# A change to a kernel

A Trainium2 kernel in raw Bass. Each change is traced through the code before it is run; then its result is given, and at the end why.

## The inputs

From the reference program:

~~~python
kernel_name = 'mk_hybrid_d1_jaxref_r8_e87bd2'
~~~

The reference program's inputs, by name, type and shape:

~~~text
L0_attn_a_hidden_state: float32 [1, 1024, 512]
L0_attn_a_wq: float32 [512, 512]
L0_attn_a_bq: float32 [512]
L0_attn_a_wk: float32 [512, 128]
L0_attn_a_bk: float32 [128]
L0_attn_a_wv: float32 [512, 128]
L0_attn_a_bv: float32 [128]
L0_attn_a_wo: float32 [512, 512]
L0_attn_a_bo: float32 [512]
L0_attn_b_scales_q: float32 [4, 4096]
L0_attn_b_scales_k: float32 [4, 1024]
L0_attn_b_scales_v: float32 [4, 1024]
L0_attn_b_scales_o: float32 [32, 512]
L0_attn_b_qw_q: int32 [512, 4096]
L0_attn_b_qw_k: int32 [512, 1024]
L0_attn_b_qw_v: int32 [512, 1024]
L0_attn_b_qw_o: int32 [4096, 512]
L0_ffn_W_base: float32 [512, 512]
L0_ffn_b_base: float32 [512]
L0_ffn_W_router: float32 [8, 512]
L0_ffn_A: float32 [8, 16, 512]
L0_ffn_B: float32 [8, 512, 16]
~~~

## The kernel

This version passes the check below. Parts that the changes do not touch are left out, as marked.

~~~python
from contextlib import ExitStack
import numpy as np
import concourse.bass as bass
from concourse import mybir
P = 128
S = 1024
D = 512
T = S // P
KC = D // P
HALF = S // 2
NH = 32
G = 8
R = NH // G
HD = D // NH
K_PART = (0, 0, 1, 0, 1, 2)
Q_PART = (0, 1, 0, 2, 1, 0)
STACK = HD * len(K_PART)
NEG = 3
KT = S // P
MM = R * (HALF // P) * 2
PTS = 4
VW = 32
TURN_AT = 4
ROWS_AT = (13, 18)
RING = 3
ITEMS = MM + 3
def max_at(k):
    return k + (k >= 4) + (k >= 12) + (k >= 16)
MAX_OF = {max_at(k): k for k in range(MM)}
BW = R * P + 2 * P
BH = R + 1
SC_B = float(P) ** -0.5
ZERO = 8.0
NE = 8
RANK = 16
ER = NE * RANK
SCALING = 2.0
EPS = 1e-5
PSCALE = 2.0 ** 15
XSCALE = 2.0 ** 10
WSCALE = 2.0 ** 12
HEADROOM = 2.0 ** 3
STAGES = 4
CHUNKS = KC + R
FW = KC * D + KC * NE + KC * ER + 2 * D
HALF_D = P // 2
F32 = mybir.dt.float32
F32R = mybir.dt.float32r
F16 = mybir.dt.float16
BF16 = mybir.dt.bfloat16
I32 = mybir.dt.int32
U32 = mybir.dt.uint32
ALU = mybir.AluOpType
ACT = mybir.ActivationFunctionType
AX = mybir.AxisListType
ds = bass.ds
def build(nc, x_d, wq_d, bq_d, wk_d, bk_d, wv_d, bv_d, wo_d, bo_d,
# ... lines 58 to 62 left out
    with ExitStack() as ctx:
        def sb(name, shape, dt=F32):
            return ctx.enter_context(nc.sbuf_tensor(name, shape, dt))
        def sem(name):
            return ctx.enter_context(nc.semaphore(name))
# ... lines 68 to 76 left out
        rti = sb("rti", [P, 2, NE], U32)
        rts = sb("rts", [P, 8, 2])
        top = sb("top", [P, 2])
        tops = sb("tops", [P, 4, G])
        factors = sb("factors", [P, G, 2])
        factor = sb("factor", [P, 2, 2])
        def ffn_weights(block):
            parts, at = [], 0
            for n in (KC * D, KC * (NE + ER), D, D):
                parts.append(block[:, at:at + n])
                at += n
            wbT_, raT_ = (w.rearrange("p (k n) -> p k n", k=KC) for w in parts[0:2])
            return wbT_, raT_, parts[2], parts[3]
        wbT, raT, bT, bb = ffn_weights(fw[:])
        wrT, aT = raT[:, :, 0:NE], raT[:, :, NE:]
        def scoped(mem, name, shape, dt=F32):
            return mem.enter_context(nc.sbuf_tensor(name, shape, dt))
# ... lines 94 to 147 left out
        QK_BANK = (2, 4, 6, 4, 6)
        SEL_BANK = (0, 2, 4, 4, 4)
        xTw = proj[:].rearrange("p (k n) -> p k n", k=KC)
        xTh_il, xTl_il = (w[:].rearrange("p k (b n f) -> p k b f n", n=P, f=2) for w in (xTh, xTl))
        def norm_views(at):
            return (at[:, 0:6 * T].rearrange("p (t n) -> p t n", n=6),
                    at[:, 6 * T:8 * T].rearrange("p (t n) -> p t n", n=2),
                    at[:, 8 * T:14 * T].rearrange("p (n t) -> p n t", t=T))
        def pairs(at):
            return at.rearrange("p (b j n) -> p b j n", b=2, j=2)
# ... lines 158 to 166 left out
        def turn_bank(phase, t):
            if phase == 2 and t >= T // 2:
                return 4 + t % 2
            if phase == 3 and t < T // 2:
                return 6 + t % 2
            return t % 2
        BASE = (6, 7, 4, 5)
        def v_slot(t, par):
            return t if t > 1 else t + T * par
        def score_bank(t, h):
            return (0, 2, 1, 3)[h] if t < T // 2 else 2 * (h % 2)
        def k_slot(t, par):
            return T - t if par else t
        ps = ctx.enter_context(nc.psum_tensor("ps", [P, 8, 512], F32))
        scratch = nc.dram_tensor("scratch", (5, 3, P, S), BF16, kind="Internal").ap()
        sp_n = nc.dram_tensor("sp_n", (KC, G, BW), F32, kind="Internal").ap()
        so_n = nc.dram_tensor("so_n", (NH, D), F32, kind="Internal").ap()
        top_d = nc.dram_tensor("top_d", (4, G), F32, kind="Internal").ap()
        by_group = "c (g n) -> g c n"
        SCALES = tuple(zip((0, 32, 64, 96), (KC * D, KC * P, KC * P, R * D),
                           (sq_d.rearrange(by_group, g=G), sk_d.rearrange(by_group, g=G), sv_d.rearrange(by_group, g=G),
                            so_d.rearrange("(g c) n -> g c n", g=G)),
                           (sp_n[:, :, 0:R * P].rearrange("c g n -> g c n"),
                            sp_n[:, :, R * P:R * P + P].rearrange("c g n -> g c n"),
                            sp_n[:, :, R * P + P:].rearrange("c g n -> g c n"),
# ... lines 192 to 206 left out
        s_xt = sem("s_xt")
# ... lines 208 to 220 left out
        s_we = sem("s_we")
# ... lines 222 to 244 left out
        s_fx = sem("s_fx")
# ... lines 246 to 250 left out
        s_wh = sem("s_wh")
        s_wlp = sem("s_wlp")
        s_xl = sem("s_xl")
        s_dq = sem("s_dq")
# ... lines 255 to 276 left out
        s_pvb = sem("s_pvb")
        s_ch_b = sem("s_ctx_hi")
        s_cx = sem("s_ctx_lo")
        s_ql = sem("s_qk_lo")
        s_op = sem("s_op")
        s_xo = sem("s_xo")
        def flat(bank, n):
            return ps[:, bank:bank + 2, :].rearrange("p b n -> p (b n)")[:, 0:n]
        def before(g, t, k):
            return (g, t - k) if t >= k else (g - 1, t - k + T)
        def after(g, t):
            return (g, t + 1) if t < T - 1 else (g + 1, 0)
        def exists(g, t):
            return not (isinstance(g, int) and g < 0)
        def steps(step):
            for g in range(G):
                for t in range(T):
                    step(g, t, g % 2)
        block = ctx.enter_context(nc.Block())
        @block.sync
        def _(sp):
# ... lines 298 to 346 left out
            def load_chunk(g, c):
                if c < KC:
                    for c0, w, w_d in ((0, R * P, qq_d), (R * P, P, qk_d), (R * P + P, P, qv_d)):
                        sp.dma_start(st[:, c % STAGES, c0:c0 + w].bitcast(I32),
                                     w_d[c * P:(c + 1) * P, ds(g * w, w)]).then_inc(s_wl[c], 16)
                    sp.dma_start(scale[:, c % 2, :],
                                 sp_n[c:c + 1, ds(g, 1), :].rearrange("o g n -> (o g n)").partition_broadcast(P)).then_inc(s_wl[c], 16)
                else:
                    h = c - KC
                    sp.dma_start(st[:, c % STAGES, 0:D].bitcast(I32), qo_d[ds(g * (R * P) + h * P, P), :]).then_inc(s_wl[c], 16)
                    sp.dma_start(scale[:, c % 2, 0:D],
                                 so_n[ds(g * R + h, 1), :].rearrange("o n -> (o n)").partition_broadcast(P)).then_inc(s_wl[c], 16)
            load_chunk(0, 0)
            load_chunk(0, 1)
            def natural(b):
                sp.wait_ge(s_fx, 2 * b + 2)
                for n in (2 * b, 2 * b + 1):
                    for f in range(2):
                        sp.dma_start(xnat[f:P:2, n, :],
                                     x[HALF // 8 * (n % 2):HALF // 8 * (n % 2) + HALF // 8, 2 * b + f, :]
                                     ).then_inc(s_nat[b], 16)
            for c in range(2, CHUNKS):
                sp.wait_ge(s_dq, c - 1)
                if c >= STAGES:
                    sp.wait_ge(s_wlp, c - STAGES + 1)
                load_chunk(0, c)
                if c in (3, 5, 7):
# ... lines 374 to 396 left out
        def _(pool):
# ... lines 398 to 435 left out
            def add_base_bias(buf, phase, bias):
                for t in range(T):
                    pool.wait_ge(s_xh, T * phase + t + 1)
                    pool.tensor_tensor(buf[:, t, :], buf[:, t, :], bias, ALU.add).then_inc(s_xb, 1)
            add_base_bias(x, 1, bb)
            def rope_add(v):
                pool.wait_ge(s_rope, v * 3 + 3)
                pool.tensor_tensor(rc1, rc1, rc2, ALU.add).then_inc(s_rpa, 1)
            def low_part(g, c, par):
                pool.wait_ge(s_wh, g * CHUNKS + c + 1)
                if c < KC:
                    pool.tensor_tensor(wl[:, par, c, :], st[:, c % STAGES, :], wh[:, par, c, :],
                                       ALU.subtract).then_inc(s_wlp, 1)
                else:
                    pool.tensor_tensor(wol[:, par, c - KC, :], st[:, c % STAGES, 0:D], woh[:, par, c - KC, :],
                                       ALU.subtract).then_inc(s_wlp, 1)
            def step(g, t, par):
                last = isinstance(g, int) and g == G - 1
                if not (last and t == T - 1):
                    rope_add(g * T + t + 1)
                if not last:
                    low_part(g + 1, t, 1 - par)
            for c in range(CHUNKS):
                low_part(0, c, 0)
            rope_add(0)
            steps(step)
            pool.wait_ge(s_lo, G * T * R)
            add_base_bias(xnat, 3, bb)
        @block.scalar
        def _(act):
            def root(phase, half):
                nrm = norms[phase][2]
                c = slice(half * T // 2, (half + 1) * T // 2)
                act.wait_ge(s_st, 2 * phase + half + 1)
                nc.scalar.activation(nrm[:, 1, c], nrm[:, 0, c], ACT.Sqrt).then_inc(s_sq, 1)
            def tokens(phase, *tiles):
                for t in tiles:
                    c = slice(t * P, (t + 1) * P)
                    dst = (xT[:, :, c], xTw[:, :, c], xTh_il[:, :, t // 2, t % 2, :], xT[:, :, c])[phase]
                    act.wait_ge(s_lntr, T * phase + t + 1)
                    nc.scalar.activation(dst, ps[:, turn_bank(phase, t), :].rearrange("p (k n) -> p k n", k=KC),
                                         ACT.Copy, scale=XSCALE if phase == 2 else 1.0).then_inc(s_xt, 1)
            root(0, 0)
            tokens(0, 0, 1, 2, 3)
            root(0, 1)
            tokens(0, 4, 5, 6, 7)
            act.wait_ge(s_wqkv, 16 * 6)
            def q_high(n, j):
                b = QK_BANK[n]
                act.wait_ge(s_qk, n + 1)
                if n >= 1:
                    act.wait_ge(s_r1, n)
# ... lines 488 to 497 left out
            def stacked(i):
                act.wait_ge(s_sel, i + 1)
                dst = ks[0:STACK, 0, :] if i == 0 else qs[0:STACK, i - 1, :]
                nc.scalar.activation(dst.rearrange("p (b n) -> p b n", b=2), ps[0:STACK, SEL_BANK[i]:SEL_BANK[i] + 2, :],
                                     ACT.Copy).then_inc(s_sva, 1)
# ... lines 503 to 518 left out
            def o_copy(u):
                act.wait_ge(s_pv, u * KT + KT)
                nc.scalar.activation(osb[:], ps[:, 3, :], ACT.Copy).then_inc(s_ob, 1)
# ... lines 522 to 545 left out
            def high_part(g, c, par):
                act.wait_ge(s_dq, g * CHUNKS + c + 1)
                if c < KC:
                    nc.scalar.activation(wh[:, par, c, :], st[:, c % STAGES, :], ACT.Copy).then_inc(s_wh, 1)
                else:
                    nc.scalar.activation(woh[:, par, c - KC, :], st[:, c % STAGES, 0:D], ACT.Copy).then_inc(s_wh, 1)
            def gate(q, p):
                act.wait_ge(s_fd, q * (T // 2) + p + 1)
                nc.scalar.activation(rts[:, 1, :], rts[:, 0, :], ACT.Exp).then_inc(s_fe, 1)
            def hidden_turned(q, p):
                act.wait_ge(s_ft, q * (T // 2) + p + 1)
                nc.scalar.activation(hidT[:, p % 2].rearrange("p j n -> p (j n)"), ps[:, 2 + p % 2, 0:2 * P],
                                     ACT.Copy).then_inc(s_fc, 1)
# ... lines 559 to 582 left out
            def values(v, par, t):
                act.wait_ge(s_rope, v * 3 + 3)
                nc.scalar.activation(vh[:, v_slot(t, par), :], ps[:, 7, P:2 * P], ACT.Copy,
                                     scale=HEADROOM / (XSCALE * WSCALE)).then_inc(s_vb, 1)
            def turned(v, t, par):
                act.wait_ge(s_qkT, v + 1)
                nc.scalar.activation(qTh[:, t % 2].rearrange("p h n -> p (h n)"), ps[:, 6, :], ACT.Copy,
                                     scale=HEADROOM / (XSCALE * WSCALE)).then_inc(s_qke, 1)
                c = k_slot(t, par) * P
                nc.scalar.activation(kTh[:, c:c + P], ps[:, 7, 0:P], ACT.Copy,
                                     scale=HEADROOM / (XSCALE * WSCALE)).then_inc(s_qke, 1)
            def context_high(g, t):
                u = g * T + t
                if exists(*before(g, t, 1)):
                    act.wait_ge(s_op, u)
                act.wait_ge(s_pvb, u + 1)
                nc.scalar.activation(cTh[:].rearrange("p h n -> p (h n)"), ps[:, 5, :], ACT.Copy,
                                     scale=1.0 / PSCALE).then_inc(s_ch_b, 1)
            def step(g, t, par):
# ... lines 602 to 606 left out
                def exponentials(h):
                    if exists(*before(g, t, 1)) is False:
                        act.wait_ge(s_nat[h], 64)
                        act.wait_ge(s_xh, 2 * T + 2 * h + 2)
                    act.wait_ge(s_nb, u * R + h + 1)
                    nc.scalar.activation(pr[:, h, 0:n], flat(score_bank(t, h), n), ACT.Exp, bias=nmb[:, h:h + 1],
                                         scale=factor[:, par, 0:1], accum_out=den[:, h:h + 1]).then_inc(s_eb, 1)
                def high(h):
                    if h % 2 == 0:
                        act.wait_ge(s_rd, u * 2 + h // 2 + 1)
                    if exists(*before(g, t, 1)):
                        act.wait_ge(s_tp[h], u * 16)
                    nc.scalar.activation(hl[:, h, 0:n], pr[:, h, 0:n], ACT.Copy,
                                         scale=rden[:, h:h + 1]).then_inc(s_hi, 1)
# ... lines 621 to 632 left out
                    return
                values(u + 1, par if t < T - 1 else 1 - par, t2)
                high(0)
                high(1)
                if not last:
                    high_part(g + 1, t, 1 - par)
                turned(u + 1, t2, par if t < T - 1 else 1 - par)
                exponentials(2)
                exponentials(3)
                if exists(*before(g, t, 1)):
                    context_high(*before(g, t, 1))
                high(2)
                high(3)
# ... lines 646 to 650 left out
            tokens(2, 6, 7)
            steps(step)
            gate(1, 0)
            context_high(G - 1, T - 1)
            hidden_turned(1, 0)
            root(3, 1)
            tokens(3, 4, 5, 6, 7)
            gate(1, 1)
            for p in range(1, T // 2 - 1):
                hidden_turned(1, p)
                gate(1, p + 1)
            hidden_turned(1, T // 2 - 1)
        @block.vector
        def _(dve):
            links = [0]
            def link(ins):
                ins.then_inc(s_dve, 1)
                links[0] += 1
                dve.wait_ge(s_dve, links[0])
            def statistics(phase, src, *tiles):
                for t in tiles:
                    nc.vector.bn_stats(norms[phase][0][:, t, :], src[:, t, :]).then_inc(s_bn, 1)
            def variances(phase, half):
# ... lines 674 to 678 left out
                link(ins)
                nc.vector.tensor_scalar(nrm[:, 0, c], mv[:, c, 1], EPS, None, ALU.add).then_inc(s_st, 1)
            def scales(phase, half):
                if (phase, half) != (3, 0):
                    variances(phase, half)
                nrm = norms[phase][2]
                c = slice(half * T // 2, (half + 1) * T // 2)
                dve.wait_ge(s_sq, 2 * phase + half + 1)
                link(nc.vector.reciprocal(nrm[:, 2, c], nrm[:, 1, c]))
                link(nc.vector.tensor_tensor(nrm[:, 3, c], nrm[:, 2, c], nrm[:, 2, c], ALU.mult))
                link(nc.vector.tensor_tensor(nrm[:, 4, c], nrm[:, 3, c], nrm[:, 0, c], ALU.mult))
                link(nc.vector.tensor_scalar(nrm[:, 4, c], nrm[:, 4, c], -0.5, 1.5, ALU.mult, ALU.add))
                link(nc.vector.tensor_tensor(nrm[:, 5, c], nrm[:, 4, c], nrm[:, 2, c], ALU.mult))
            def normal(phase, src, *tiles):
                mv, nrm = norms[phase][1:3]
                slots = xhs[phase]
                for t in tiles:
                    i = T * phase + t
                    if t >= len(slots) or phase == 2:
                        dve.wait_ge(s_lntr, i - len(slots) + 1)
                    nc.vector.tensor_scalar(slots[t % len(slots)], src[:, t, :], mv[:, t, 0:1], nrm[:, 5, t:t + 1],
                                            ALU.subtract, ALU.mult).then_inc(s_xh, 1)
            dve.wait_ge(s_cst, 16)
            nc.vector.tensor_copy(identb[:], ident[:]).then_inc(s_idb, 1)
# ... lines 703 to 732 left out
            def normalise_scales():
                dve.wait_ge(s_sn, 16 * 4)
                for i, (r0, n, _, _) in enumerate(SCALES):
                    rows = slice(r0, r0 + G)
                    nc.vector.tensor_reduce(top[rows, 0:1], sn[rows, 0:n], AX.X, ALU.max,
                                            apply_absolute_value=True).then_inc(s_snn, 1)
                    dve.wait_ge(s_snn, 2 * i + 1)
                    link(nc.vector.tensor_scalar(top[rows, 0:1], top[rows, 0:1], 1e-30, None, ALU.max))
                    link(nc.vector.reciprocal(top[rows, 1:2], top[rows, 0:1]))
                    nc.vector.tensor_scalar(sn[rows, 0:n], sn[rows, 0:n], top[rows, 1:2], WSCALE,
                                            ALU.mult, ALU.mult).then_inc(s_snn, 1)
            def weight(n):
                dve.wait_ge(s_wt, n + 1)
                src = ps[:, 2 * (n % 2), :]
                if n < KC:
                    dst = wbT[:, n, :]
                elif n == KC:
                    dst, src = aT, src.rearrange("p (k n) -> p k n", k=KC)
                elif n == KC + 1:
                    dst = bT
                else:
                    dst, src = wrT, src[:, 0:KC * NE].rearrange("p (k n) -> p k n", k=KC)
                nc.vector.tensor_copy(dst, src).then_inc(s_we, 1)
            def maxima(u, f, k0, k1, bank):
                for k in range(k0, k1):
                    dve.wait_ge(s_mm, u * MM + k + 1)
                    nc.vector.tensor_reduce(mx[:, f, k // 2, k % 2:k % 2 + 1], ps[:, bank(k), :], AX.X,
                                            ALU.max).then_inc(s_mx, 1)
            def negate(u, f, first=False):
                dve.wait_ge(s_mx, u * MM + MM)
                if not first:
                    dve.wait_ge(s_rt, u * 2)
                nc.vector.tensor_reduce(nm[:, 0, :], mx[:, f], AX.X, ALU.max, negate=True).then_inc(s_ch, 1)
                dve.wait_ge(s_ch, u * 5 + 1)
                nc.vector.tensor_copy(mparts[:, :, 0], nm[:, 0, :]).then_inc(s_ch, 1)
                dve.wait_ge(s_ch, u * 5 + 2)
                nc.vector.tensor_tensor(nm[:, 1, :], nm[:, 0, :], mparts[:, :, 0], ALU.subtract).then_inc(s_ch, 1)
                dve.wait_ge(s_ch, u * 5 + 3)
                nc.vector.tensor_copy(mparts[:, :, 1], nm[:, 1, :]).then_inc(s_ch, 1)
                dve.wait_ge(s_ch, u * 5 + 4)
                nc.vector.tensor_tensor(mparts[:, :, 2], nm[:, 1, :], mparts[:, :, 1], ALU.subtract).then_inc(s_ch, 1)
# ... lines 774 to 782 left out
            def in_ring(k):
                return max_at(k) % RING
# ... lines 785 to 801 left out
                        maxima(u + 2, f, 4, MM, in_ring)
                    else:
                        if f == 0:
                            normalise_scales()
                        for n in (range(KC - 1), range(KC, KC + 3))[f]:
                            weight(n)
            maxima(0, 0, 0, MM, lambda k: k % RING)
            negate(0, 0, True)
            maxima(1, 1, 0, 20, lambda k: k % RING)
            values_in(0)
            maxima(1, 1, 20, 28, lambda k: k % RING)
            values_in(1)
            maxima(1, 1, 28, MM, lambda k: k % RING)
# ... lines 815 to 819 left out
            def attended(*tiles):
                for i in tiles:
                    dve.wait_ge(s_wom, i + 1)
                    dve.wait_ge(s_xb, i + 1)
                    nc.vector.tensor_tensor(x[:, i, :], x[:, i, :], ps[:, BASE[i % 4], :], ALU.add).then_inc(s_xa, 1)
                    dve.wait_ge(s_xa, i + 1)
                    statistics(1, x, i)
            def route(q, p):
                i = q * (T // 2) + p
                logits, top8 = rt8[:, 0], rt8[:, 1]
                hidden = ps[:, 2 + p % 2, 0:2 * (NE + ER)].rearrange("p (j n) -> p j n", j=2)
                if i >= 1:
                    dve.wait_ge(s_hw, i)
                dve.wait_ge(s_fh, i + 1)
                link(nc.vector.tensor_copy(logits, hidden[:, :, 0:NE]))
                for j in range(2):
                    ins = nc.vector.max(top8[:, j, :], logits[:, j, :])
                link(ins)
                nc.vector.tensor_tensor(rts[:, 0, :], top8[:, :, 1], top8[:, :, 0], ALU.subtract).then_inc(s_fd, 1)
                for j in range(2):
                    ins = nc.vector.max_index(rti[:, j, :], top8[:, j, :], logits[:, j, :])
                link(ins)
                ranks = rts[:, 4:6, :].rearrange("p j a -> p (j a)").rearrange("p (j a) -> p j a", j=2)
                shares = rts[:, 6:8, :].rearrange("p j a -> p (j a)").rearrange("p (j a) -> p j a", j=2)
                link(nc.vector.tensor_copy(ranks, rti[:, :, 0:2]))
                link(nc.vector.tensor_tensor(pick, iota8[:].rearrange("p (j a n) -> p j a n", j=1, a=1).broadcast_to([P, 2, 2, NE]),
                                             ranks.unsqueeze(3).broadcast_to([P, 2, 2, NE]), ALU.is_equal))
                dve.wait_ge(s_fe, i + 1)
                link(nc.vector.tensor_scalar(rts[:, 2, :], rts[:, 1, :], 1.0, 1.0 / SCALING, ALU.add, ALU.mult))
                link(nc.vector.reciprocal(shares[:, :, 0], rts[:, 2, :]))
                link(nc.vector.tensor_tensor(shares[:, :, 1], rts[:, 1, :], shares[:, :, 0], ALU.mult))
                link(nc.vector.tensor_tensor(pick, pick, shares.unsqueeze(3).broadcast_to([P, 2, 2, NE]), ALU.mult))
                link(nc.vector.tensor_tensor(logits, pick[:, :, 0, :], pick[:, :, 1, :], ALU.add))
                if p >= 2:
                    dve.wait_ge(s_ft, i - 1)
                for j in range(2):
                    ins = nc.vector.tensor_tensor(hid[:, p % 2, j, :].rearrange("p (e r) -> p e r", e=NE),
                                                  hidden[:, j, NE:].rearrange("p (e r) -> p e r", e=NE),
                                                  logits[:, j, :].unsqueeze(2).broadcast_to([P, NE, RANK]), ALU.mult)
                ins.then_inc(s_hw, 1)
            def dequantise(g, c):
                if c < KC:
                    dve.wait_ge(s_wl[c], g * 64 + 64)
                    w, sc = st[:, c % STAGES, :], scale[:, c % 2, :]
                else:
                    dve.wait_ge(s_wl[c], g * 32 + 32)
                    w, sc = st[:, c % STAGES, 0:D], scale[:, c % 2, 0:D]
                nc.vector.scalar_tensor_tensor(w, w.bitcast(I32), -ZERO, sc, ALU.add, ALU.mult).then_inc(s_dq, 1)
            def mixed(q, buf, *tiles):
                for t in tiles:
                    i = T * q + t
                    dve.wait_ge(s_fy, i + 1)
                    dve.wait_ge(s_xb, T * (q + 1) + t + 1)
                    nc.vector.tensor_tensor(buf[:, t, :], buf[:, t, :], ps[:, BASE[t % 4], :], ALU.add).then_inc(s_fx, 1)
                    if q == 0:
                        dve.wait_ge(s_fx, i + 1)
                        statistics(2, x, t)
            def low_tokens(*tiles):
                for t in tiles:
                    dve.wait_ge(s_xt, 2 * T + t + 1)
                    nc.vector.scalar_tensor_tensor(xTl_il[:, :, t // 2, t % 2, :],
                                                   ps[:, turn_bank(2, t), :].rearrange("p (k n) -> p k n", k=KC), XSCALE,
                                                   xTh_il[:, :, t // 2, t % 2, :], ALU.mult, ALU.subtract).then_inc(s_xl, 1)
            attended(0, 1, 2, 3)
            scales(1, 0)
# ... lines 885 to 893 left out
            dequantise(0, 0)
            dequantise(0, 1)
            route(0, 1)
            mixed(0, x, 0, 1)
            dequantise(0, 2)
            dequantise(0, 3)
            route(0, 2)
            mixed(0, x, 2, 3)
            scales(2, 0)
            normal(2, x, 0, 1, 2, 3)
            dequantise(0, 4)
            dequantise(0, 5)
            route(0, 3)
# ... lines 907 to 913 left out
            def values_low(v, par, t):
                dve.wait_ge(s_vb, v + 1)
                slot = v_slot(t, par)
                nc.vector.scalar_tensor_tensor(vl[:, slot, :], ps[:, 7, P:2 * P], HEADROOM / (XSCALE * WSCALE),
                                               vh[:, slot, :], ALU.mult, ALU.subtract).then_inc(s_vl, 1)
            def rope_cos(v, t):
                dve.wait_ge(s_pj, v + 1)
                if not (isinstance(v, int) and v == 0):
                    dve.wait_ge(s_qkT, v)
                nc.vector.tensor_tensor(rc1.rearrange("p (h a d) -> p h a d", h=BH, a=2),
                                        rotary_in().rearrange("p h (a d) -> p h a d", a=2),
                                        cos[:, t:t + 1, :].unsqueeze(2).broadcast_to([P, BH, 2, HALF_D]),
                                        ALU.mult).then_inc(s_rope, 1)
            def rotary_in():
                return ps[:, 6:8, :].rearrange("p b n -> p (b n)")[:, 0:BH * P].rearrange("p (h d) -> p h d", h=BH)
            def rope_sin(t):
                sn = sin[:, t:t + 1, :].broadcast_to([P, BH, HALF_D])
                o = rc2.rearrange("p (h d) -> p h d", h=BH)
                nc.vector.scalar_tensor_tensor(o[:, :, 0:HALF_D], rotary_in()[:, :, HALF_D:], -1.0, sn,
                                               ALU.mult, ALU.mult).then_inc(s_rope, 1)
                nc.vector.tensor_tensor(o[:, :, HALF_D:], rotary_in()[:, :, 0:HALF_D], sn, ALU.mult).then_inc(s_rope, 1)
            def maximum(u, h, n, par):
                dve.wait_ge(s_sc, u * R + h + 1)
                nc.vector.tensor_reduce(nmr[:, h:h + 1], flat(score_bank(n // P - 1, h), n), AX.X, ALU.max, negate=True).then_inc(s_mxb, 1)
                dve.wait_ge(s_mxb, u * R + h + 1)
                nc.vector.tensor_scalar(nmb[:, h:h + 1], nmr[:, h:h + 1], factor[:, par, 0:1], None,
                                        ALU.mult).then_inc(s_nb, 1)
            def group_factor(g, par):
                nc.vector.tensor_copy(factor[:, par, :], factors[:, ds(g, 1), :].rearrange("p o a -> p (o a)")).then_inc(s_fcr, 1)
            def invert(u, a):
                dve.wait_ge(s_eb, u * R + 2 * a + 2)
                nc.vector.tensor_scalar(rden[:, 2 * a:2 * a + 2], den[:, 2 * a:2 * a + 2], 1.0 / PSCALE, None,
                                        ALU.mult).then_inc(s_dn, 1)
                dve.wait_ge(s_dn, u * 2 + a + 1)
                nc.vector.reciprocal(rden[:, 2 * a:2 * a + 2], rden[:, 2 * a:2 * a + 2]).then_inc(s_rd, 1)
            def low(u, h, n):
                dve.wait_ge(s_hi, u * R + h + 1)
                nc.vector.scalar_tensor_tensor(hl[:, h, n:2 * n], pr[:, h, 0:n], rden[:, h:h + 1], hl[:, h, 0:n],
                                               ALU.mult, ALU.subtract).then_inc(s_lo, 1)
            def turned(v, t, par):
                dve.wait_ge(s_qke, v * 2 + 2)
                nc.vector.scalar_tensor_tensor(qTl[:, t % 2].rearrange("p h n -> p (h n)"), ps[:, 6, :],
                                               HEADROOM / (XSCALE * WSCALE), qTh[:, t % 2].rearrange("p h n -> p (h n)"),
                                               ALU.mult, ALU.subtract).then_inc(s_ql, 1)
                c = slice(k_slot(t, par) * P, (k_slot(t, par) + 1) * P)
                nc.vector.scalar_tensor_tensor(kTl[:, c], ps[:, 7, 0:P], HEADROOM / (XSCALE * WSCALE), kTh[:, c],
                                               ALU.mult, ALU.subtract).then_inc(s_ql, 1)
            def add(v, t, par):
                dve.wait_ge(s_op, v + 1)
                if isinstance(v, int) and v < T:
                    for b in (t // 2,) if t < 5 else (2, 3):
                        dve.wait_ge(s_nat[b], 64)
                nc.vector.scalar_tensor_tensor(xnat[:, t, :], ps[:, 4, :], factor[:, par, 1:2], xnat[:, t, :],
                                               ALU.mult, ALU.add).then_inc(s_xo, 1)
# ... lines 968 to 973 left out
            def step(g, t, par):
# ... lines 975 to 984 left out
                if end:
                    maximum(u, 0, n, par)
                    low(u - 1, 3, (one[1] + 1) * P)
                    maximum(u, 1, n, par)
                    maximum(u, 2, n, par)
                    invert(u, 0)
                    low(u, 0, n)
                    maximum(u, 3, n, par)
                    low(u, 1, n)
                    invert(u, 1)
                    low(u, 2, n)
                    low(u, 3, n)
                    add(u - 2, two[1], par)
                    context_low(*one)
                    final_statistics(two[1])
                    return
                maximum(u, 0, n, par)
                if exists(*one):
                    low(u - 1, 3, (one[1] + 1) * P)
                if not last:
                    dequantise(g + 1, t)
                rope_cos(u + 1, t2)
                rope_sin(t2)
                maximum(u, 1, n, par)
                invert(u, 0)
                values_low(u + 1, par if t < T - 1 else 1 - par, t2)
                if last and t == T - 2:
                    scales(3, 0)
# ... lines 1013 to 1032 left out
            def final_statistics(*tiles):
                for t in tiles:
                    dve.wait_ge(s_xo, (G - 1) * T + t + 1)
                    statistics(3, xnat, t)
# ... lines 1037 to 1058 left out
            add(G * T - 1, T - 1, (G - 1) % 2)
            final_statistics(T - 1)
            scales(3, 1)
            normal(3, xnat, 4, 5, 6, 7)
            for p in range(1, T // 2):
                route(1, p)
                mixed(1, xnat, 2 * p - 2, 2 * p - 1)
            mixed(1, xnat, T - 2, T - 1)
        @block.tensor
        def _(pe):
            mm = nc.tensor.matmul
            def tokens(phase, *tiles):
                slots = xhs[phase]
                for t in tiles:
                    i = T * phase + t
                    pe.wait_ge(s_xh, i + 1)
                    if i >= 2:
                        pe.wait_ge(s_xt, i - 1)
                    if phase == 2 and t in (4, 5):
                        pe.wait_ge(s_fx, t + 3)
                    elif phase == 2 and t >= 2:
                        pe.wait_ge(s_xl, t - 1)
                    elif phase == 3 and t < 2:
                        pe.wait_ge(s_ql, G * T * 2)
                    elif phase == 3 and t in (4, 5):
                        pe.wait_ge(s_eb, G * T * R)
                    for k in range(KC):
                        ins = nc.tensor.transpose(ps[:, turn_bank(phase, t), k * P:(k + 1) * P],
                                                  slots[t % len(slots)][:, k * P:(k + 1) * P], ident[:])
                    ins.then_inc(s_lntr, 1)
            def keep_busy(bank, src, w):
                mm(ps[:, bank, 0:w], ident[:], src[:, 0, 0:w], start=True, stop=True)
            pe.wait_ge(s_cst, 16)
            tokens(0, *range(T))
            pe.wait_ge(s_wqkv, 16 * 6)
            pe.wait_ge(s_xt, T)
            def project_a(n, c, k):
                if c == 0 and k == 0 and n == 3:
# ... lines 1097 to 1139 left out
            def weight(n):
                if n == 0:
                    pe.wait_ge(s_raw, 16)
                    pe.wait_ge(s_rw, 4 * G)
                if n >= 2:
                    pe.wait_ge(s_we, n - 1)
                if n == KC:
                    pe.wait_ge(s_rawa, 16 * (2 + KC))
                for k in range(KC):
                    if n < KC:
                        src, dst = raw[:, k, n * P:(n + 1) * P], ps[:, 2 * (n % 2), k * P:(k + 1) * P]
                    elif n == KC:
                        src, dst = raw[:, 0, k * P:(k + 1) * P], ps[:, 2 * (n % 2), k * P:(k + 1) * P]
                    elif n == KC + 1:
                        src, dst = raw[:, 2, k * P:(k + 1) * P], ps[:, 2 * (n % 2), k * P:(k + 1) * P]
                    else:
                        src, dst = raw[0:NE, 1, k * P:(k + 1) * P], ps[:, 2 * (n % 2), k * NE:(k + 1) * NE]
                    ins = nc.tensor.transpose(dst, src, ident[0:src.shape[0], 0:src.shape[0]])
                ins.then_inc(s_wt, 1)
            def maximum(g, f, k, bank):
                h, qt, kh = k // 8, k // 2 % 4, k % 2
                mm(ps[:, bank, :], qs[0:STACK, ds(g * R + h, 1), f * HALF + qt * P:f * HALF + (qt + 1) * P],
                   ks[0:STACK, ds(g, 1), kh * HALF:(kh + 1) * HALF], start=True, stop=True).then_inc(s_mm, 1)
# ... lines 1163 to 1172 left out
            def maxima(g, f, k0, k1):
                for k in range(k0, k1):
                    bank_free(g * 2 + f - 2, max_at(k))
                    maximum(g, f, k, max_at(k) % RING)
# ... lines 1177 to 1321 left out
            def mixture(q, weights, src, between):
                wb, ra, wbt, _ = weights
                def hidden(p):
                    if p >= 2:
                        pe.wait_ge(s_fc, q * (T // 2) + p - 1)
                    elif q == 1:
                        pe.wait_ge(s_eb, G * T * R)
                    for j in range(2):
                        t = 2 * p + j
                        pe.wait_ge(s_xt, T * (2 * q + 1) + t + 1)
                        for k in range(KC):
                            ins = mm(ps[:, 2 + p % 2, j * (NE + ER):(j + 1) * (NE + ER)], src[:, k, t * P:(t + 1) * P],
                                     ra[:, k, :], start=(k == 0), stop=(k == KC - 1))
                    ins.then_inc(s_fh, 1)
                def base(t):
                    if t >= 4:
                        pe.wait_ge(s_fx, T * q + t - 3)
                    elif q == 0:
                        pe.wait_ge(s_xa, t + 5)
                    elif t < 2:
                        pe.wait_ge(s_xt, 3 * T + 4)
                    else:
                        pe.wait_ge(s_xo, G * T)
                    for k in range(KC):
                        mm(ps[:, BASE[t % 4], :], src[:, k, t * P:(t + 1) * P], wb[:, k, :], start=(k == 0), stop=False)
                def turn_hidden(p):
                    pe.wait_ge(s_hw, q * (T // 2) + p + 1)
                    for j in range(2):
                        ins = nc.tensor.transpose(ps[:, 2 + p % 2, j * P:(j + 1) * P], hid[:, p % 2, j, :], ident[:])
                    ins.then_inc(s_ft, 1)
                def low_rank(p):
                    pe.wait_ge(s_fc, q * (T // 2) + p + 1)
                    for j in range(2):
                        mm(ps[:, BASE[(2 * p + j) % 4], :], hidT[:, p % 2, j, :], wbt,
                           start=False, stop=True).then_inc(s_fy, 1)
                hidden(0)
                base(0)
                base(1)
                between()
                for p in range(1, T // 2):
                    hidden(p)
                    if p > 1 or q == 0:
                        turn_hidden(p - 1)
                    base(2 * p)
                    low_rank(p - 1)
                    if q == 0 and p == T // 2 - 1:
                        tokens(2, 0, 1)
                    base(2 * p + 1)
                    if q == 0 and p == T // 2 - 1:
                        tokens(2, 2, 3)
                    elif q == 1 and p == 1:
                        tokens(3, 4, 5, 6, 7)
                turn_hidden(T // 2 - 1)
                low_rank(T // 2 - 1)
            mixture(0, (wbT, raT, bT, bb), xTw, lambda: tokens(1, 4, 5, 6, 7))
            def products(out, left, right, start, stop):
                for i, ((lh, ll), (rh, rl)) in enumerate(zip(left, right)):
                    mm(out, lh, rh, start=(start and i == 0), stop=False)
                    mm(out, lh, rl, start=False, stop=False)
                    ins = mm(out, ll, rh, start=False, stop=(stop and i == len(left) - 1))
                return ins
            def project(v, t, half, par):
                c = slice(t * P, (t + 1) * P)
                c0, c1 = ((0, R * P), (R * P, BW))[half]
                return products(ps[:, 6 + half, 0:c1 - c0], [(xTh[:, k, c], xTl[:, k, c]) for k in range(KC)],
                                [(wh[:, par, k, c0:c1], wl[:, par, k, c0:c1]) for k in range(KC)], True, True)
            def project_all(v, g, t, par):
                if t == 0:
                    pe.wait_ge(s_wlp, g * CHUNKS + KC)
                if isinstance(v, int) and v < T:
                    pe.wait_ge(s_xl, 2 * (t // 2) + 2)
                project(v, t, 1, par)
                project(v, t, 0, par).then_inc(s_pj, 1)
# ... lines 1395 to 1416 left out
            def output_second(g, t, par):
                output(g * T + t, (2, 3), par)
# ... lines 1419 to 1508 left out
_INS = ['L0_attn_a_hidden_state', 'L0_attn_a_wq', 'L0_attn_a_bq', 'L0_attn_a_wk', 'L0_attn_a_bk', 'L0_attn_a_wv',
# ... lines 1510 to 1520 left out
def kernel(**inputs):
# ... lines 1522 to 1525 left out
    for name, a in [(n, inputs[n]) for n in _INS] + list(constants().items()):
        a = np.ascontiguousarray(a)
        arrays[f"in_{name}_dram"] = a
        args.append(nc.dram_tensor(f"in_{name}_dram", a.shape, mybir.dt.from_np(a.dtype), kind="ExternalInput").ap())
    args.append(nc.dram_tensor("out_0_dram", (1, S, D), F32, kind="ExternalOutput").ap())
# ... lines 1531 to 1534 left out
~~~

## The check

Each version is built for the chip and then run in the instruction-level simulator with its race detector on. The run must end, and the outputs must be finite and agree with the reference within bounds. A version can fail by a data race, a semaphore race, a deadlock, NaN or inf, wrong values, a read of memory that it has not written, or a refusal by the build. The simulator fills memory that was never written with NaN and refuses most reads of bytes that still belong to an earlier tile. The race detector takes semaphore waits and drains, with what follows from them, as order. Queue order serves between TensorE's matmuls and transposes, except in the row-tile case below; on another engine it does not order a compute instruction's write after an earlier compute instruction's read, whatever the distance. It also counts as data races, when nothing orders them, two engines on one PSUM bank and 32-partition quadrant, reads included; two matmuls from different row tiles of one tiling mode into one bank and quadrant; and two Pool instructions in which different Q7 cores both read or both write the same 16 partitions, the cores being counted from each operand's start partition. A wait on an engine's compute instruction covers its earlier compute instructions. Most reads of SBUF or PSUM bytes last written under another tensor's name are refused, padding included.

## Change 1, to the kernel above

~~~diff
--- before.py
+++ after.py
@@ -42,6 +42,7 @@
 HEADROOM = 2.0 ** 3
 STAGES = 4
 CHUNKS = KC + R
+FC = D + NE + ER
 FW = KC * D + KC * NE + KC * ER + 2 * D
 HALF_D = P // 2
 F32 = mybir.dt.float32
@@ -80,6 +81,10 @@
         tops = sb("tops", [P, 4, G])
         factors = sb("factors", [P, G, 2])
         factor = sb("factor", [P, 2, 2])
+        wmax = sb("wmax", [P, 3 * KC])
+        wtop = sb("wtop", [P, 3])
+        wtops = sb("wtops", [P, 3 * P])
+        wf = sb("wf", [P, 11])
         def ffn_weights(block):
             parts, at = [], 0
             for n in (KC * D, KC * (NE + ER), D, D):
@@ -182,6 +187,7 @@
         sp_n = nc.dram_tensor("sp_n", (KC, G, BW), F32, kind="Internal").ap()
         so_n = nc.dram_tensor("so_n", (NH, D), F32, kind="Internal").ap()
         top_d = nc.dram_tensor("top_d", (4, G), F32, kind="Internal").ap()
+        wtop_d = nc.dram_tensor("wtop_d", (P, 3), F32, kind="Internal").ap()
         by_group = "c (g n) -> g c n"
         SCALES = tuple(zip((0, 32, 64, 96), (KC * D, KC * P, KC * P, R * D),
                            (sq_d.rearrange(by_group, g=G), sk_d.rearrange(by_group, g=G), sv_d.rearrange(by_group, g=G),
@@ -280,6 +286,9 @@
         s_ql = sem("s_qk_lo")
         s_op = sem("s_op")
         s_xo = sem("s_xo")
+        s_wm = sem("s_weight_maxima")
+        s_wmt = sem("s_weight_tops")
+        s_x3 = sem("s_x3_lo")
         def flat(bank, n):
             return ps[:, bank:bank + 2, :].rearrange("p b n -> p (b n)")[:, 0:n]
         def before(g, t, k):
@@ -358,6 +367,10 @@
                                  so_n[ds(g * R + h, 1), :].rearrange("o n -> (o n)").partition_broadcast(P)).then_inc(s_wl[c], 16)
             load_chunk(0, 0)
             load_chunk(0, 1)
+            sp.wait_ge(s_wm, 4)
+            sp.dma_start(wtop_d, wtop[:]).then_inc(s_wmt, 16)
+            sp.wait_ge(s_wmt, 16)
+            sp.dma_start(wtops[:], wtop_d.rearrange("p i -> (p i)").partition_broadcast(P)).then_inc(s_wmt, 16)
             def natural(b):
                 sp.wait_ge(s_fx, 2 * b + 2)
                 for n in (2 * b, 2 * b + 1):
@@ -455,6 +468,10 @@
                     rope_add(g * T + t + 1)
                 if not last:
                     low_part(g + 1, t, 1 - par)
+                elif t < KC:
+                    pool.wait_ge(s_wh, G * CHUNKS + t + 1)
+                    pool.tensor_tensor(wl[:, 0, t, 0:FC], st[:, t, 0:FC], wh[:, 0, t, 0:FC],
+                                       ALU.subtract).then_inc(s_wlp, 1)
             for c in range(CHUNKS):
                 low_part(0, c, 0)
             rope_add(0)
@@ -471,7 +488,7 @@
             def tokens(phase, *tiles):
                 for t in tiles:
                     c = slice(t * P, (t + 1) * P)
-                    dst = (xT[:, :, c], xTw[:, :, c], xTh_il[:, :, t // 2, t % 2, :], xT[:, :, c])[phase]
+                    dst = (xT[:, :, c], xTw[:, :, c], xTh_il[:, :, t // 2, t % 2, :], xTh[:, :, c])[phase]
                     act.wait_ge(s_lntr, T * phase + t + 1)
                     nc.scalar.activation(dst, ps[:, turn_bank(phase, t), :].rearrange("p (k n) -> p k n", k=KC),
                                          ACT.Copy, scale=XSCALE if phase == 2 else 1.0).then_inc(s_xt, 1)
@@ -636,6 +653,9 @@
                 high(1)
                 if not last:
                     high_part(g + 1, t, 1 - par)
+                elif t < KC:
+                    act.wait_ge(s_dq, G * CHUNKS + t + 1)
+                    nc.scalar.activation(wh[:, 0, t, 0:FC], st[:, t, 0:FC], ACT.Copy).then_inc(s_wh, 1)
                 turned(u + 1, t2, par if t < T - 1 else 1 - par)
                 exponentials(2)
                 exponentials(3)
@@ -688,7 +708,10 @@
                 link(nc.vector.tensor_tensor(nrm[:, 3, c], nrm[:, 2, c], nrm[:, 2, c], ALU.mult))
                 link(nc.vector.tensor_tensor(nrm[:, 4, c], nrm[:, 3, c], nrm[:, 0, c], ALU.mult))
                 link(nc.vector.tensor_scalar(nrm[:, 4, c], nrm[:, 4, c], -0.5, 1.5, ALU.mult, ALU.add))
-                link(nc.vector.tensor_tensor(nrm[:, 5, c], nrm[:, 4, c], nrm[:, 2, c], ALU.mult))
+                if phase == 3:
+                    link(nc.vector.scalar_tensor_tensor(nrm[:, 5, c], nrm[:, 4, c], XSCALE, nrm[:, 2, c], ALU.mult, ALU.mult))
+                else:
+                    link(nc.vector.tensor_tensor(nrm[:, 5, c], nrm[:, 4, c], nrm[:, 2, c], ALU.mult))
             def normal(phase, src, *tiles):
                 mv, nrm = norms[phase][1:3]
                 slots = xhs[phase]
@@ -805,6 +828,36 @@
                             normalise_scales()
                         for n in (range(KC - 1), range(KC, KC + 3))[f]:
                             weight(n)
+                if last:
+                    weight_maxima()
+            def weight_maxima():
+                dve.wait_ge(s_we, KC + 3)
+                for i, w in enumerate((wbT, aT, wrT)):
+                    nc.vector.tensor_reduce(wmax[:, i * KC:(i + 1) * KC], w, AX.X, ALU.max,
+                                            apply_absolute_value=True).then_inc(s_wm, 1)
+                dve.wait_ge(s_wm, 3)
+                nc.vector.tensor_reduce(wtop[:], wmax[:].rearrange("p (i k) -> p i k", i=3), AX.X, ALU.max).then_inc(s_wm, 1)
+            def weight_factors():
+                dve.wait_ge(s_wmt, 32)
+                link(nc.vector.tensor_reduce(wf[:, 0:3], wtops[:].rearrange("p (q i) -> p i q", i=3), AX.X, ALU.max))
+                link(nc.vector.tensor_scalar(wf[:, 0:3], wf[:, 0:3], 1e-30, None, ALU.max))
+                link(nc.vector.reciprocal(wf[:, 3:6], wf[:, 0:3]))
+                link(nc.vector.tensor_scalar(wf[:, 6:9], wf[:, 0:3], 1.0 / (XSCALE * WSCALE), None, ALU.mult))
+                for i in (9, 10):
+                    link(nc.vector.scalar_tensor_tensor(wf[:, i:i + 1], wf[:, 0:1], 1.0 / SCALING, wf[:, 4:5],
+                                                        ALU.mult, ALU.mult))
+            def weight_scaled(t):
+                dve.wait_ge(s_wlp, (G - 1) * CHUNKS + STAGES + t + 1)
+                nc.vector.tensor_scalar(st[:, t, 0:D], wbT[:, t, :], wf[:, 3:4], WSCALE, ALU.mult, ALU.mult)
+                nc.vector.tensor_scalar(st[:, t, D:D + NE], wrT[:, t, :], wf[:, 5:6], WSCALE, ALU.mult, ALU.mult)
+                nc.vector.tensor_scalar(st[:, t, D + NE:FC], aT[:, t, :], wf[:, 4:5], WSCALE,
+                                        ALU.mult, ALU.mult).then_inc(s_dq, 1)
+            def low_tokens_last(*tiles):
+                for t in tiles:
+                    c = slice(t * P, (t + 1) * P)
+                    dve.wait_ge(s_xt, 3 * T + t + 1)
+                    nc.vector.tensor_tensor(xTl[:, :, c], ps[:, turn_bank(3, t), :].rearrange("p (k n) -> p k n", k=KC),
+                                            xTh[:, :, c], ALU.subtract).then_inc(s_x3, 1)
             maxima(0, 0, 0, MM, lambda k: k % RING)
             negate(0, 0, True)
             maxima(1, 1, 0, 20, lambda k: k % RING)
@@ -831,7 +884,10 @@
                 if i >= 1:
                     dve.wait_ge(s_hw, i)
                 dve.wait_ge(s_fh, i + 1)
-                link(nc.vector.tensor_copy(logits, hidden[:, :, 0:NE]))
+                if q == 0:
+                    link(nc.vector.tensor_copy(logits, hidden[:, :, 0:NE]))
+                else:
+                    link(nc.vector.tensor_scalar(logits, hidden[:, :, 0:NE], wf[:, 8:9], None, ALU.mult))
                 for j in range(2):
                     ins = nc.vector.max(top8[:, j, :], logits[:, j, :])
                 link(ins)
@@ -845,7 +901,10 @@
                 link(nc.vector.tensor_tensor(pick, iota8[:].rearrange("p (j a n) -> p j a n", j=1, a=1).broadcast_to([P, 2, 2, NE]),
                                              ranks.unsqueeze(3).broadcast_to([P, 2, 2, NE]), ALU.is_equal))
                 dve.wait_ge(s_fe, i + 1)
-                link(nc.vector.tensor_scalar(rts[:, 2, :], rts[:, 1, :], 1.0, 1.0 / SCALING, ALU.add, ALU.mult))
+                if q == 0:
+                    link(nc.vector.tensor_scalar(rts[:, 2, :], rts[:, 1, :], 1.0, 1.0 / SCALING, ALU.add, ALU.mult))
+                else:
+                    link(nc.vector.scalar_tensor_tensor(rts[:, 2, :], rts[:, 1, :], 1.0, wf[:, 9:11], ALU.add, ALU.mult))
                 link(nc.vector.reciprocal(shares[:, :, 0], rts[:, 2, :]))
                 link(nc.vector.tensor_tensor(shares[:, :, 1], rts[:, 1, :], shares[:, :, 0], ALU.mult))
                 link(nc.vector.tensor_tensor(pick, pick, shares.unsqueeze(3).broadcast_to([P, 2, 2, NE]), ALU.mult))
@@ -870,8 +929,11 @@
                     i = T * q + t
                     dve.wait_ge(s_fy, i + 1)
                     dve.wait_ge(s_xb, T * (q + 1) + t + 1)
-                    nc.vector.tensor_tensor(buf[:, t, :], buf[:, t, :], ps[:, BASE[t % 4], :], ALU.add).then_inc(s_fx, 1)
-                    if q == 0:
+                    if q == 1:
+                        nc.vector.scalar_tensor_tensor(buf[:, t, :], ps[:, BASE[t % 4], :], wf[:, 6:7], buf[:, t, :],
+                                                       ALU.mult, ALU.add).then_inc(s_fx, 1)
+                    else:
+                        nc.vector.tensor_tensor(buf[:, t, :], buf[:, t, :], ps[:, BASE[t % 4], :], ALU.add).then_inc(s_fx, 1)
                         dve.wait_ge(s_fx, i + 1)
                         statistics(2, x, t)
             def low_tokens(*tiles):
@@ -897,6 +959,7 @@
             mixed(0, x, 0, 1)
             dequantise(0, 2)
             dequantise(0, 3)
+            weight_factors()
             route(0, 2)
             mixed(0, x, 2, 3)
             scales(2, 0)
@@ -988,10 +1051,12 @@
                     maximum(u, 1, n, par)
                     maximum(u, 2, n, par)
                     invert(u, 0)
+                    low_tokens_last(0, 1)
                     low(u, 0, n)
                     maximum(u, 3, n, par)
                     low(u, 1, n)
                     invert(u, 1)
+                    low_tokens_last(2, 3)
                     low(u, 2, n)
                     low(u, 3, n)
                     add(u - 2, two[1], par)
@@ -1003,6 +1068,8 @@
                     low(u - 1, 3, (one[1] + 1) * P)
                 if not last:
                     dequantise(g + 1, t)
+                elif t < KC:
+                    weight_scaled(t)
                 rope_cos(u + 1, t2)
                 rope_sin(t2)
                 maximum(u, 1, n, par)
@@ -1062,7 +1129,11 @@
             normal(3, xnat, 4, 5, 6, 7)
             for p in range(1, T // 2):
                 route(1, p)
+                if p == 1:
+                    low_tokens_last(4, 5)
                 mixed(1, xnat, 2 * p - 2, 2 * p - 1)
+                if p == 1:
+                    low_tokens_last(6, 7)
             mixed(1, xnat, T - 2, T - 1)
         @block.tensor
         def _(pe):
@@ -1082,6 +1153,8 @@
                         pe.wait_ge(s_ql, G * T * 2)
                     elif phase == 3 and t in (4, 5):
                         pe.wait_ge(s_eb, G * T * R)
+                    elif phase == 3:
+                        pe.wait_ge(s_x3, t - 1)
                     for k in range(KC):
                         ins = nc.tensor.transpose(ps[:, turn_bank(phase, t), k * P:(k + 1) * P],
                                                   slots[t % len(slots)][:, k * P:(k + 1) * P], ident[:])
@@ -1328,7 +1401,13 @@
                         pe.wait_ge(s_eb, G * T * R)
                     for j in range(2):
                         t = 2 * p + j
-                        pe.wait_ge(s_xt, T * (2 * q + 1) + t + 1)
+                        if q == 1:
+                            if t == 0:
+                                pe.wait_ge(s_wlp, G * CHUNKS + KC)
+                            pe.wait_ge(s_x3, t + 1)
+                            ins = last_products(ps[:, 2 + p % 2, j * (NE + ER):(j + 1) * (NE + ER)], t, D, FC, True)
+                            continue
+                        pe.wait_ge(s_xt, T + t + 1)
                         for k in range(KC):
                             ins = mm(ps[:, 2 + p % 2, j * (NE + ER):(j + 1) * (NE + ER)], src[:, k, t * P:(t + 1) * P],
                                      ra[:, k, :], start=(k == 0), stop=(k == KC - 1))
@@ -1339,9 +1418,12 @@
                     elif q == 0:
                         pe.wait_ge(s_xa, t + 5)
                     elif t < 2:
-                        pe.wait_ge(s_xt, 3 * T + 4)
+                        pe.wait_ge(s_x3, T // 2)
                     else:
                         pe.wait_ge(s_xo, G * T)
+                    if q == 1:
+                        last_products(ps[:, BASE[t % 4], :], t, 0, D, False)
+                        return
                     for k in range(KC):
                         mm(ps[:, BASE[t % 4], :], src[:, k, t * P:(t + 1) * P], wb[:, k, :], start=(k == 0), stop=False)
                 def turn_hidden(p):
@@ -1364,13 +1446,15 @@
                         turn_hidden(p - 1)
                     base(2 * p)
                     low_rank(p - 1)
+                    if q == 1 and p == 1:
+                        tokens(3, 4, 5)
                     if q == 0 and p == T // 2 - 1:
                         tokens(2, 0, 1)
                     base(2 * p + 1)
                     if q == 0 and p == T // 2 - 1:
                         tokens(2, 2, 3)
                     elif q == 1 and p == 1:
-                        tokens(3, 4, 5, 6, 7)
+                        tokens(3, 6, 7)
                 turn_hidden(T // 2 - 1)
                 low_rank(T // 2 - 1)
             mixture(0, (wbT, raT, bT, bb), xTw, lambda: tokens(1, 4, 5, 6, 7))
@@ -1380,6 +1464,10 @@
                     mm(out, lh, rl, start=False, stop=False)
                     ins = mm(out, ll, rh, start=False, stop=(stop and i == len(left) - 1))
                 return ins
+            def last_products(out, t, c0, c1, stop):
+                c = slice(t * P, (t + 1) * P)
+                return products(out, [(xTh[:, k, c], xTl[:, k, c]) for k in range(KC)],
+                                [(wh[:, 0, k, c0:c1], wl[:, 0, k, c0:c1]) for k in range(KC)], True, stop)
             def project(v, t, half, par):
                 c = slice(t * P, (t + 1) * P)
                 c0, c1 = ((0, R * P), (R * P, BW))[half]
~~~

### Trace

**1. Hunks in order.**
- Constant FC = 512+8+128 = 648.
- SBUF tensors wmax, wtop, wtops, wf; DRAM tensor wtop_d; semaphores s_wm, s_wmt, s_x3.
- SP: two DMAs, behind s_wm 4 and s_wmt 16.
- Pool: in the last group, for t<4, a subtraction into wl[:,0,t,0:FC].
- ACT: phase 3 tokens go to xTh; in the last group, for t<4, a copy into wh[:,0,t,0:FC].
- DVE scales: XSCALE folded in for phase 3.
- DVE: weight_maxima, weight_factors, weight_scaled and low_tokens_last are new; route and mixed use wf when q is 1.
- DVE call sites: weight_factors after dequantise(0,3), low_tokens_last in the end step and at p==1 of the final loop.
- PE tokens: phase 3 tiles outside 0, 1, 4, 5 wait for s_x3 >= t-1.
- PE mixture(1): hidden and base use last_products, with waits on s_x3 and s_wlp. tokens(3,4,5) comes before base(3), and tokens(3,6,7) after it.

**2. Weight maxima and the SP queue.** Could `sp.wait_ge(s_wm, 4)` stall something that DVE needs first? The three reductions bring s_wm to 3 and the fourth to 4. They wait for s_we >= 7, which is weights 0 to 6. The call stands at the end of `group_a` when `last`, before `attended(0, 1, 2, 3)`. After load_chunk(0,1) SP already had to wait for s_dq >= 1, which DVE raises at `dequantise(0, 0)`, later in its own order. The new wait is therefore met earlier than the old one. s_wmt reaches 16 after the store and 32 after the broadcast load, which is what weight_factors waits for. The store to wtop_d is thus complete before it is read.

**3. Scaling arithmetic.** Are the factor columns matched? Index 0 is wbT, 1 is aT, 2 is wrT. wf[3:6] holds the reciprocals and wf[6:9] holds top/(XSCALE*WSCALE). Logits use wf[8], which is the router's. The base result uses wf[6]. For the hidden part, the gate denominator is (1+e)*top0/(2*top1), so hid carries XSCALE*WSCALE/top0. That is the scale of the base sum in the same bank, so low_rank adds correctly. Each wf step is linked to the next by s_dve.

**4. st, wh and wl reuse in group 7.** CHUNKS is 8. weight_scaled(0) waits for s_wlp >= 56+4+0+1 = 61. That is low_part(7,4), the last user of slot 0. For t=3 the wait is 64, chunk 7, slot 3. s_dq then goes to 65..68, and ACT waits for 64+t+1. s_wh goes to 65..68 with Pool waiting for the same values, and s_wlp to 65..68. PE waits for 68 in hidden(0). For wh[:,0], the last reader is the projection of v=55. In step(7,0) ACT has passed `values(57, ...)`, which needs rope_cos(57) and hence s_pj >= 58. The order holds. 648 columns fit in the 768 that c0:c1 of project reads.

**5. xTh and xTl overwritten by phase 3.** PE tokens(3,0) waits for s_ql >= 128, so projection 63 has completed. ACT's write follows s_lntr 25 and DVE's write of xTl follows s_xt 25. No projection is still reading. tensor_tensor there has one PSUM input and one SBUF input, which is legal.

**6. Banks 6 and 7.** Tiles 0 and 2 share bank 6, and tiles 1 and 3 share bank 7. Tile 2 waits for s_x3 >= 1 and tile 3 for s_x3 >= 2. base(0) in bank 6 and base(1) in bank 7 wait for s_x3 >= 4, so DVE's reads are over. The PE and ACT call sites of tokens(3, 0..3) are left out, so whether `low_tokens_last(0, 1)` ahead of `maximum(u, 3, n, par)` can stall there is not decided by the printed lines.

**7. The second half, tiles 4 to 7.** Does every wait have a supplier in front of it? The queues read as follows.

ACT, after the steps: `root(3, 1)`, `tokens(3, 4, 5, 6, 7)`, `gate(1, 1)`.

DVE: `normal(3, xnat, 4, 5, 6, 7)`, then for p=1 `route(1, p)`, `low_tokens_last(4, 5)`, mixed tiles 0 and 1, `low_tokens_last(6, 7)`.

PE at p=1: hidden(1), base(2), low_rank(0), tokens(3,4,5), base(3), tokens(3,6,7).

Values: PE tokens(3,4) and (3,5) have i=28 and 29 and take the `t in (4, 5)` branch, which waits only for s_eb 256. They go to banks 0 and 1, and s_lntr reaches 29 and 30. ACT copies them, so s_xt reaches 30. PE tokens(3,6) has i=30. Its s_xt >= 29 is met, then the last branch gives `pe.wait_ge(s_x3, t - 1)` = 5.

s_x3 stands at 4, from tiles 0..3 in the end step. The fifth increment is low_tokens_last(4), which DVE issues only after the whole of route(1,1).

**8. Can route(1,1) finish?** There i = 1*4+1 = 5. s_fh >= 6 is met by hidden(1). DVE computes the logits and top8 and raises s_fd to 6. Then comes `dve.wait_ge(s_fe, i + 1)` = 6. s_fe rises once per gate: four for q=0, gate(1,0) the fifth, gate(1,1) the sixth. ACT issues gate(1,1) only after tokens(3,7), and tokens(3,6) first waits for s_lntr >= 24+6+1 = 31. That increment belongs to PE's tokens(3,6), which waits for s_x3 >= 5.

The cycle is: PE waits for DVE's s_x3 5; DVE waits in route(1,1) for ACT's s_fe 6; ACT waits in tokens(3,6) for PE's s_lntr 31. Each queue issues in order, so none can go past. Previously PE's tokens(3,6) needed only s_xh and s_xt 29, so ACT could reach its gate.

**9. Could an omitted line open the cycle?** The final parts of ACT and DVE are printed without a gap around these calls. s_x3 is a new semaphore and its only increment is in low_tokens_last, all of whose calls are added lines. Even a different place for gate(1,1) is excluded, since gate(1,1) needs the s_fd of route(1,1) and stands in print after the tokens call.

**10. Weighing.** The arithmetic, the buffer reuse and the counters of the weight path close. The three-engine cycle in steps 7 and 8 does not depend on timing and is met on every schedule, late in the program. No earlier race or illegal operand was found in the printed lines. A stall already in the end step, if the left-out order has one, would be of the same kind. The forecast is a deadlock among PE, DVE and ACT at phase 3, tile 6.

Verdict before the run: it deadlocks (chance of passing: 3 in 100).

### Result

The version deadlocked.

~~~text
DeadlockException: Deadlock detected!
simulate(): machine quiescent with 31 timeline(s) still parked — deadlock:
  core 0 I-1069: parked on SemWait { wait: SyncWait { sync_type: semaphore, id: 167, ant_name: Some("s_fx"), wait_mode: sem_ge_imm, wait_value: Some(9), wait_reg: None }, receive_overhead_ns: 0 }
  core 0 I-16648: parked on SemWait { wait: SyncWait { sync_type: semaphore, id: 220, ant_name: Some("s_x3_lo"), wait_mode: sem_ge_imm, wait_value: Some(5), wait_reg: None }, receive_overhead_ns: 29 }
  core 0 I-16797: parked on SemWait { wait: SyncWait { sync_type: semaphore, id: 96, ant_name: Some("barrier_Pool_Activation_PE_DVE_SP_gather"), wait_mode: sem_ge_imm, wait_value: Some(4), wait_reg: None }, receive_overhead_ns: 8 }
  core 0 I-3894: parked on SemWait { wait: SyncWait { sync_type: semaphore, id: 120, ant_name: Some("s_lntr"), wait_mode: sem_ge_imm, wait_value: Some(31), wait_reg: None }, receive_overhead_ns: 8 }
[cut]
~~~

## Trying a fix

Step 8 found it: PE is parked at `s_x3_lo` 5, ACT at `s_lntr` 31; the DVE line is cut. A repair must release `gate(1, 1)` before ACT needs tile 6, leaving PE's bank guard intact. Reordering ACT does that directly.

~~~diff
--- before.py
+++ after.py
@@ -675,6 +675,7 @@
             hidden_turned(1, 0)
             root(3, 1)
-            tokens(3, 4, 5, 6, 7)
+            tokens(3, 4, 5)
             gate(1, 1)
+            tokens(3, 6, 7)
             for p in range(1, T // 2 - 1):
                 hidden_turned(1, p)
~~~

`gate(1, 1)` now needs only `s_fd` 6, which follows `hidden(1)`. Then `s_fe` 6 frees DVE, tiles 4 and 5 raise `s_x3` to 6, and PE turns tiles 6 and 7. Counts and allocations stay unchanged. The remaining risks are a left-out slot length in `xhs[3]` of one, which would stall `normal`, and a value or race fault that the deadlock hid. The printed waits favour passing. Chance of passing: 85 in 100.

The patched version passed the check.

The run bears out the cause and the forecast; the patched version was not run on a chip. The patch cures the cycle and keeps the change whole. "now needs only `s_fd` 6" is too narrow: `tokens(3, 4, 5)` still precedes the gate and needs s_lntr 30. ACT's copies of tiles 6 and 7 now wait behind the gate. "A repair must release `gate(1, 1)` before ACT needs tile 6" is too strict: by the printed waits, `low_tokens_last(4, 5)` ahead of `route(1, p)` at p = 1 would open the cycle too (not tried).

## Why change 1 failed

The rule comes from the code: each engine passes its own waits in order, so waits that close a ring across three queues are met on no schedule.

In the kernel before the change, tile 6 had no s_x3 wait, so ACT's same order was harmless.

A chip would hang too, since the Trainium skill's page on debugging hangs lists an unsatisfiable set of semaphore waits as a cause (not run).

The trace in hindsight. The forecast was right, and by the real cause. Step 8 decided it, on the values set up in step 7, and both hold.

Step 6 rested on left-out lines and left open a stall around `low_tokens_last(0, 1)` in the end step. The first result settles it: PE is parked at s_x3 5, a wait that its queue reaches only after `base(0)` has passed s_x3 4. The arithmetic of step 3 was not tested by that run, which ended before any output comparison. The patched version passed the comparison, so its outputs agree with the reference within the bounds.

To carry over. When a change adds a wait on another engine, follow that engine's queue up to the increment that meets it. Check that nothing ahead of that increment depends, directly or through a third queue, on an instruction queued behind the new wait. Here the third queue was ScalarE's, with the gate behind the copy of the tile that now waits.
